# A change to a kernel

A Trainium2 kernel in raw Bass. Each change is traced through the code before it is run; then its result is given, and at the end why.

## The inputs

From the reference program:

~~~python
kernel_name = 'mk_xattn_ffn_d4_seqx_r8_9ecff3'
~~~

The reference program's inputs, by name, type and shape:

~~~text
x: float32 [16, 64, 128]
ctx_1024: float32 [16, 64, 128]
fside_1x16xSxS2_0: float32 [1, 16, 64, 64]
mask_BxS2_if0: int32 [16, 64]
mask_Bx1xSxS2_ik1: int32 [16, 1, 64, 64]
L0_xattn_Wq: float32 [128, 128]
L0_xattn_bq: float32 [128]
L0_xattn_Wk: float32 [128, 128]
L0_xattn_bk: float32 [128]
L0_xattn_Wv: float32 [128, 128]
L0_xattn_bv: float32 [128]
L0_xattn_Wo: float32 [128, 128]
L0_xattn_bo: float32 [128]
L0_ffn_gate_w: float32 [128, 8]
L0_ffn_gate_b: float32 [8]
L0_ffn_rw1: float32 [8, 128, 256]
L0_ffn_rb1: float32 [8, 256]
L0_ffn_rw2: float32 [8, 128, 256]
L0_ffn_rb2: float32 [8, 256]
L0_ffn_rw3: float32 [8, 256, 128]
L0_ffn_rb3: float32 [8, 128]
L0_ffn_sw1: float32 [2, 128, 256]
L0_ffn_sb1: float32 [2, 256]
L0_ffn_sw2: float32 [2, 128, 256]
L0_ffn_sb2: float32 [2, 256]
L0_ffn_sw3: float32 [2, 256, 128]
L0_ffn_sb3: float32 [2, 128]
L1_xattn_wqg: float32 [128]
L1_xattn_bqg: float32 [128]
L1_xattn_wkg: float32 [128]
L1_xattn_bkg: float32 [128]
L1_xattn_wvg: float32 [128]
L1_xattn_bvg: float32 [128]
L1_xattn_wql: float32 [128]
L1_xattn_bql: float32 [128]
L1_xattn_wkl: float32 [128]
L1_xattn_bkl: float32 [128]
L1_xattn_wvl: float32 [128]
L1_xattn_bvl: float32 [128]
L1_xattn_wp: float32 [128]
L1_xattn_bp: float32 [128]
L1_ffn_weight_q: int8 [128, 128]
L1_ffn_weight_scale: float32 [128]
L1_ffn_bias: float32 [128]
L2_xattn_Wk: float32 [128, 128]
L2_xattn_bk: float32 [128]
L2_xattn_Wv: float32 [128, 128]
L2_xattn_bv: float32 [128]
L2_xattn_Wq: float32 [128, 128]
L2_xattn_bq: float32 [128]
L2_xattn_Woff: float32 [80, 128]
L2_xattn_boff: float32 [80]
L2_xattn_Wo: float32 [128, 128]
L2_xattn_bo: float32 [128]
L2_ffn_scores: float32 [512, 8]
L2_ffn_expert_weights: float32 [512, 2]
L2_ffn_expert_indices: int32 [512, 2]
L2_ffn_w1: float32 [8, 128, 512]
L2_ffn_w2: float32 [8, 512, 128]
L2_ffn_bias: float32 [128]
L3_xattn_W_q: float32 [128, 128]
L3_xattn_b_q: float32 [128]
L3_xattn_W_k: float32 [128, 128]
L3_xattn_b_k: float32 [128]
L3_xattn_W_v: float32 [128, 128]
L3_xattn_b_v: float32 [128]
L3_xattn_W_o: float32 [128, 128]
L3_xattn_b_o: float32 [128]
L3_ffn_w_gate: float32 [384, 128]
L3_ffn_w_up: float32 [384, 128]
L3_ffn_w_down: float32 [128, 384]
~~~

## The kernel

This version passes the check below. Parts that the changes do not touch are left out, as marked.

~~~python
from contextlib import ExitStack
import numpy as np
import concourse.bass as bass
from concourse import mybir
P = 128
B, S, D = 16, 64, 128
T = B * S
NT = T // P
H, HD = 16, 8
NK = 5
NE, NSH, TOPK, FH = 8, 2, 2, 256
T2 = 512
I3 = 384
EPS = 1e-5
# ... lines 15 to 27 left out
NC_EXP = len(COLS)
# ... lines 29 to 31 left out
NQ = NE + NSH
ACT_BLOCKS = (1, 4, 7)
C_ID = 0
C_HM = C_ID + P
C_BIAS1 = C_HM + 4
C_LAST = C_BIAS1 + 1
# ... lines 38 to 79 left out
def build(nc, A, out):
    ctx = ExitStack()
    with ctx:
        def sb(name, shape, dt=F32):
            return ctx.enter_context(nc.sbuf_tensor(name, shape, dt))
        def sem(name):
            return ctx.enter_context(nc.semaphore(name))
        V, G, PE, AC = nc.vector, nc.gpsimd, nc.tensor, nc.scalar
        const = sb("const", [P, C_END])
        rows = sb("rows", [P, len(ROWS), D])
        cols = sb("cols", [P, NC_EXP + 4 * NQ + 2])
        mats = sb("mats", [P, len(MATS), D])
        woff = sb("woff", [P, 2, S])
        x_tm = sb("x_tm", [P, NT, D])
        h_tm = sb("h_tm", [P, NT, D])
        h_fm = sb("h_fm", [P, T])
        ctx_fm = sb("ctx_fm", [P, T])
        ctx_tm = sb("ctx_tm", [P, NT, D])
        stats = sb("stats", [P, NT, 6])
        mv = sb("mv", [P, NT, 2])
        rstd = sb("rstd", [P, NT])
# ... lines 101 to 104 left out
        ps = ctx.enter_context(nc.psum_tensor("ps", [P, 8, 512], F32))
# ... lines 106 to 112 left out
        ident = const[:, C_ID:C_ID + P]
        dve_chain, pool_chain = sem("dve_chain"), sem("pool_chain")
        chained = {"dve": 0, "pool": 0}
        def dve_link(ins):
            chained["dve"] += 1
            ins.then_inc(dve_chain, 1)
            V.wait_ge(dve_chain, chained["dve"])
# ... lines 120 to 127 left out
        x_in, const_in, ctxf_in, rest_in = [sem("x_in0"), sem("x_in1")], sem("const_in"), sem("ctxf_in"), sem("rest_in")
        cols_in, rows0_in = sem("cols_in"), sem("rows0_in")
        REST = 16 * 11
        moe0_in = sem("moe0_in")
        x_done = sem("x_done")
        hf_ready = sem("hf_ready")
        b3 = sb("b3", [NQ, D])
        gate_w = sb("gate_w", [P, NE])
        gate_b = sb("gate_b", [P, NE])
        w1 = weights[:, 0:NQ * FH].rearrange("p (e h) -> p e h", e=NQ)
        w2 = weights[:, NQ * FH:2 * NQ * FH].rearrange("p (e h) -> p e h", e=NQ)
        w3 = weights[:, 2 * NQ * FH:3 * NQ * FH].rearrange("p (e k d) -> p e k d", e=NQ, k=2)
        block = ctx.enter_context(nc.Block())
        first_mats = 4
        mats0_in = sem("mats0_in")
        @block.sync
        def _(sp):
            x_rows = A["x"].rearrange("(j p) d -> p j d", p=P)
            for k in range(2):
                sp.dma_start(x_tm[:, 4 * k:4 * k + 4], x_rows[:, 4 * k:4 * k + 4]).then_inc(x_in[k], 16)
            sp.dma_start(const[:], A["const"]).then_inc(const_in, 16)
            sp.dma_start(cols[:], A["cols"]).then_inc(cols_in, 16)
# ... lines 150 to 152 left out
            sp.dma_start(w1, A["moe0_w1"]).then_inc(moe0_in, 16)
            sp.dma_start(w2, A["moe0_w2"]).then_inc(moe0_in, 16)
            sp.dma_start(w3, A["moe0_w3"]).then_inc(moe0_in, 16)
            sp.dma_start(b3[:], A["moe0_b3"]).then_inc(moe0_in, 16)
            sp.dma_start(gate_w[:], A["gate_w"]).then_inc(moe0_in, 16)
            sp.dma_start(gate_b[:], A["gate_b"].partition_broadcast(P)).then_inc(moe0_in, 16)
# ... lines 159 to 163 left out
        def _(act):
            act.dma_start(mats[:, 0:first_mats], A["mats"][:, 0:first_mats]).then_inc(mats0_in, 16)
            act.dma_start(ctx_fm[:], A["ctx_fm"]).then_inc(ctxf_in, 16)
        cleared = sem("cleared")
        TABLE_SET, V4_CLEAR, KV_CLEAR, AB_CLEAR, V4_CLEAR_AGAIN = 1, 2, 3, 4, 5
        table = sb("table", [P, 2])
        @block.gpsimd
        def _(pool):
            G.memset(table[:], 1.0).then_inc(cleared, 1)
            G.memset(v4[:], 0.0).then_inc(cleared, 1)
        n_sub, n_fm = [0], [0]
        stat_ready, std_ready, tr_ready = sem("var"), sem("std"), sem("hT")
        shift_ready, h_first, h_rest = sem("shift"), sem("h_first"), sem("h_rest")
        shift = sb("shift", [P, NT])
# ... lines 178 to 180 left out
        def layernorm(feature_major=True, between=None):
# ... lines 182 to 185 left out
            def _(dve):
# ... lines 187 to 195 left out
                V.tensor_scalar(rstd[:], mv[:, :, 1], EPS, None, ALU.add).then_inc(stat_ready, 1)
# ... lines 197 to 207 left out
            def _(act):
                if n == 0:
                    act.wait_ge(cleared, TABLE_SET)
                AC.activation(table[:, 1:2], table[:, 0:1], ACT.Sqrt)
                act.wait_ge(stat_ready, n + 1)
                AC.activation(rstd[:], rstd[:], ACT.Sqrt).then_inc(std_ready, 1)
                act.wait_ge(shift_ready, n + 1)
                for j in range(ON_DVE, NT):
                    ins = AC.activation(h_tm[:, j, :], x_tm[:, j, :], ACT.Identity, bias=shift[:, j:j + 1],
                                        scale=rstd[:, j:j + 1])
# ... lines 218 to 220 left out
                if feature_major:
                    for k in range(2):
                        act.wait_ge(tr_ready, 2 * nf + k + 1)
                        AC.activation(h_fm[:, 512 * k:512 * k + 512], ps[:, 4 + k, :], ACT.Copy)\
                            .then_inc(hf_ready, 1)
            if feature_major:
                @block.tensor
                def _(pe):
                    if n == 0:
                        pe.wait_ge(const_in, 16)
                    for k in range(2):
                        if k == 0:
                            pe.wait_ge(h_first, n + 1)
                        else:
                            pe.wait_ge(h_rest, 2 * n + 2)
                        for j in range(4):
# ... lines 237 to 242 stand in the diff
            dve_link(ins)
        def wait_h_tm(eng):
            eng.wait_ge(h_first, n_sub[0])
            eng.wait_ge(h_rest, 2 * n_sub[0])
        def wait_h_fm(eng, half=1):
            eng.wait_ge(hf_ready, 2 * n_fm[0] - 1 + half)
# ... lines 249 to 251 left out
        SCALE = 1.0 / float(np.sqrt(np.float32(HD)))
# ... lines 253 to 256 left out
        bias = arena[:, 8192:9216]
# ... lines 258 to 261 left out
        def keys_values(n, layer, wk, wv, bq, bk, bv, masked, work, banks, ready, keys=None):
            s = lambda name: sem(f"{layer}_{name}")
# ... lines 264 to 300 left out
            def spread_values(act, parts=range(4)):
                act.wait_ge(v_sb, 5 if masked else 4)
                act.wait_ge(cleared, V4_CLEAR_AGAIN if masked else V4_CLEAR)
# ... lines 304 to 313 left out
            def _(pe):
                ready(pe)
                if layer == "L0":
# ... lines 317 to 335 left out
            def _(act):
                ready(act)
                act.wait_ge(cols_in, 16)
                for k in range(0 if keys else 2):
                    act.wait_ge(k_ps, k + 1)
                    AC.activation(k_fm[:, 512 * k:512 * k + 512], ps[:, 6 + k, :], ACT.Identity,
                                  bias=col(bk)).then_inc(k_sb, 1)
            @block.vector
            def _(dve):
                ready(dve)
                dve.wait_ge(const_in, 16)
                dve.wait_ge(cols_in, 16)
# ... lines 348 to 354 stand in the diff
                kx_ready, vx_ready, bq_ok, v_sb = prepared
            s = lambda name: sem(f"{layer}_{name}")
            bo_added = s("bo_added")
# ... lines 358 to 362 left out
            q_ps, q_sb = (s("q_ps"), s("q_sb")) if masked else (l0_q_ps, l0_q_sb)
            q_ok, mx_ready, clean = (s("q_ok"), s("max"), s("clean")) if masked else (None, None, None)
# ... lines 365 to 367 left out
            of_ready, y_ready, y_added = s("o_fm"), s("y"), s("y_added")
            if masked:
                @block.tensor
                def _(pe):
                    pe.wait_ge(x_done, n)
                    for k in range(2):
                        wait_h_fm(pe, k)
                        PE.matmul(ps[:, 6 + k, :], mat(wq), h_fm[:, 512 * k:512 * k + 512],
                                  start=True, stop=True).then_inc(q_ps, 1)
                @block.scalar
                def _(act):
                    act.wait_ge(bq_ok, 1)
                    for k in range(2):
                        act.wait_ge(q_ps, k + 1)
                        AC.activation(q_fm[:, 512 * k:512 * k + 512], ps[:, 6 + k, :], ACT.Identity,
                                      bias=bqs[:, 1:2]).then_inc(q_sb, 1)
# ... lines 384 to 389 left out
            else:
                @block.gpsimd
                def _(pool):
                    wait_h_tm(pool)
                    pool.wait_ge(rows0_in, 16)
                    pool.wait_ge(v_sb, 4)
                    G.tensor_tensor(x_tm[:], x_tm[:], over(row(bo), 1, NT), ALU.add).then_inc(bo_added, 1)
            @block.tensor
            def _(pe):
                pe.wait_ge(q_ok if masked else q_sb, 1)
                pe.wait_ge(kx_ready, 1)
                def scores(t):
                    if t == NT // 2:
                        pe.wait_ge(q_ok if masked else q_sb, 2)
# ... lines 404 to 418 left out
                def transposes(j):
                    pe.wait_ge(clean if masked else exp_ready, j + 1)
                    if j == 0 and not masked:
                        pe.wait_ge(v_sb, 4)
                    for k in range(2):
                        if j >= 1:
                            pe.wait_ge(pt_ready, 2 * (j - 1) + k + 1)
                        for c in range(4):
                            ins = PE.transpose(ps[:, 4 + k, 128 * c:128 * c + 128],
                                               prob[j % 3][:, (4 * k + c) * 128:(4 * k + c + 1) * 128], ident)
# ... lines 429 to 446 left out
                for t in range(NT + 3):
                    if t + 1 < NT:
                        scores(t + 1)
                    if 0 <= t - 1 < NT and not masked:
# ... lines 451 to 453 left out
                    if 0 <= t - 1 < NT and masked:
                        transposes(t - 1)
                    if 0 <= t - 3 < NT:
                        j = t - 3
                        pe.wait_ge(of_ready, j + 1)
                        if j >= 1:
# ... lines 460 to 465 stand in the diff
                    if t < NT:
                        act.wait_ge(sub_ready, t + 1)
                        AC.activation(prob[t % 3], prob[t % 3], ACT.Exp).then_inc(exp_ready, 1)
                    if 0 <= t - 1 < NT:
                        j = t - 1
                        if j >= 2:
                            act.wait_ge(o_ready, j - 1)
                        for k in range(2):
# ... lines 474 to 479 stand in the diff
                    wait_h_tm(pool)
                    pool.wait_ge(rest_in, REST)
                    pool_link(G.tensor_tensor(x_tm[:], x_tm[:], over(row(bo), 1, NT), ALU.add))
                    for j in range(NT):
                        pool.wait_ge(mx_ready, j + 1)
                        pr3 = prob[j % 3].rearrange("p (h k) -> p h k", h=H)
                        G.tensor_tensor(pr3, pr3, over(mx[:, j % 2], 2, S), ALU.subtract).then_inc(sub_ready, 1)
            @block.vector
            def _(dve):
                if masked:
                    guard_queries(dve, 0)
                    dve.wait_ge(bm_ready, NT)
                for t in range(NT + 5):
                    if t < NT:
# ... lines 494 to 499 left out
                        if masked:
# ... lines 501 to 509 left out
                        else:
# ... lines 511 to 516 left out
                            for g in range(2):
                                dve.wait_ge(dve_chain, marks[g])
                                V.tensor_tensor(pr[:, g::2], sc[g], over(mx4[:, g::2], 3, S), ALU.subtract)\
# ... lines 520 to 522 left out
                    if t == 0 and masked:
                        guard_queries(dve, 1)
                    if 0 <= t - 1 < NT and masked:
# ... lines 526 to 528 left out
                    if 0 <= t - 3 < NT:
                        j = t - 3
                        dve.wait_ge(o_ready, j + 1)
                        if masked:
                            dve_link(V.tensor_scalar(rb, ps[:, 6, 128:256], 1.0, None, ALU.max))
                            V.reciprocal(rb, rb).then_inc(rb_ready, 1)
                        else:
                            V.reciprocal(rb, ps[:, 6, 128:256]).then_inc(rb_ready, 1)
                        dve.wait_ge(rb_ready, j + 1)
                        V.tensor_tensor(o_fm[:, j * P:j * P + P], ps[:, 6, 0:128], rb, ALU.mult).then_inc(of_ready, 1)
                    if 0 <= t - 4 < NT:
                        j = t - 4
                        if j == 0 and not masked:
                            dve.wait_ge(bo_added, 1)
                        dve.wait_ge(y_ready, j + 1)
                        V.tensor_tensor(x_tm[:, j], x_tm[:, j], ps[:, 7, 0:128], ALU.add).then_inc(y_added, 1)
# ... lines 545 to 551 stand in the diff
            k_ps, k_sb, kx_ready = s("k_ps"), s("k_sb"), s("kx")
            v_ps, v_sb, vx_ready, bq_ok = s("v_ps"), s("v_sb"), s("vx"), s("bq")
            vdup = arena[:, 7168:9216].rearrange("p (i b e) -> p i b e", i=4, b=4)
            v_banks = (2, 3, 4, 5)
            @block.tensor
            def _(pe):
                pe.wait_ge(mats0_in, 16)
                pe.wait_ge(ctxf_in, 16)
                for k in range(2):
                    PE.matmul(ps[:, 6 + k, :], mat("L0_xattn_Wk"), ctx_fm[:, 512 * k:512 * k + 512],
                              start=True, stop=True).then_inc(k_ps, 1)
            def keep_keys(act):
                act.wait_ge(cols_in, 16)
                for k in range(2):
                    act.wait_ge(k_ps, k + 1)
                    AC.activation(k_fm[:, 512 * k:512 * k + 512], ps[:, 6 + k, :], ACT.Identity,
                                  bias=col("L0_xattn_bk")).then_inc(k_sb, 1)
            layernorm(between=keep_keys)
            @block.tensor
            def _(pe):
# ... lines 572 to 581 left out
                for k in range(2):
                    wait_h_fm(pe, k)
                    PE.matmul(ps[:, 6 + k, :], mat("L0_xattn_Wq"), h_fm[:, 512 * k:512 * k + 512],
# ... lines 585 to 588 left out
            def _(act):
                act.wait_ge(bq_ok, 1)
                for k in range(2):
                    act.wait_ge(l0_q_ps, k + 1)
                    AC.activation(q_fm[:, 512 * k:512 * k + 512], ps[:, 6 + k, :], ACT.Identity,
                                  bias=bqs[:, 0:1], scale=SCALE).then_inc(l0_q_sb, 1)
                AC.activation(table[:, 1:2], table[:, 0:1], ACT.Exp)
                act.wait_ge(cleared, V4_CLEAR)
                for part in range(4):
                    h2, par = part // 2, part % 2
                    r = slice(64 * h2, 64 * h2 + 64)
                    c0 = (par * 2 + h2) * HD
                    for g in range(4):
# ... lines 602 to 604 left out
                        ins = AC.activation(dst, src, ACT.Copy)
                    ins.then_inc(vx_ready, 1)
            @block.vector
            def _(dve):
                dve.wait_ge(const_in, 16)
                dve.wait_ge(cols_in, 16)
                V.tensor_scalar(bqs[:, 0:1], col("L0_xattn_bq"), SCALE, None, ALU.mult).then_inc(bq_ok, 1)
                for k in range(2):
                    dve.wait_ge(k_sb, k + 1)
                    src = k_fm[:, 512 * k:512 * k + 512].rearrange("p (b k) -> p b k", b=8)
                    for h in range(4):
                        ins = V.tensor_scalar(kx[:, 8 * k:8 * k + 8, h], src, const[:, C_HM + h:C_HM + h + 1], None, ALU.mult)
                    ins.then_inc(kx_ready, 1)
                dve.wait_ge(rows0_in, 16)
                for g in range(4):
                    dve.wait_ge(v_ps, g + 1)
                    V.tensor_tensor(vdup[:, g], ps[:, v_banks[g], :].rearrange("p (b e) -> p b e", b=4),
                                    over(row("L0_xattn_bv"), 1, 4), ALU.add).then_inc(v_sb, 1)
# ... lines 623 to 630 stand in the diff
            by_ps = s("bias_ps")
            up_ps, silu_ok, glu_ok, y_ps, y_added = s("up_ps"), s("silu"), s("glu"), s("y_ps"), s("y_added")
            lin_ps = s("lin_ps")
# ... lines 634 to 638 left out
            m8 = arena[:, 320:328]
            back = arena[:, 328:336]
            gates = arena[:, 336:336 + NT * NQ].rearrange("p (j e) -> p j e", j=NT)
# ... lines 642 to 648 stand in the diff
                return cols[:, i:i + 1]
            def pick_first(src, dst):
                dve_link(V.tensor_reduce(m8, src, AX.X, ALU.max))
                dve_link(V.tensor_tensor(t2, src, over(m8, 2, NE), ALU.is_equal))
                dve_link(V.tensor_tensor(t2, t2, over(back, 1, NT), ALU.mult))
                dve_link(V.tensor_reduce(m8, t2, AX.X, ALU.max))
                dve_link(V.tensor_tensor(dst, t2, over(m8, 2, NE), ALU.is_equal))
            def logits(dve):
                dve.wait_ge(lg_ps, 1)
# ... lines 658 to 660 left out
                V.tensor_tensor(t1, lg, over(m8, 2, NE), ALU.subtract).then_inc(shifted, 1)
            def probabilities(dve):
                dve.wait_ge(powered, 1)
                dve_link(V.tensor_reduce(m8, pr, AX.X, ALU.add))
                dve_link(V.reciprocal(m8, m8))
                dve_link(V.tensor_tensor(pr, pr, over(m8, 2, NE), ALU.mult))
                pick_first(pr, first)
            def second(dve):
                dve_link(V.scalar_tensor_tensor(out=t1, in0=first, scalar=-2.0, in1=pr, op0=ALU.mult, op1=ALU.add))
                dve_link(V.tensor_tensor(lg, first, pr, ALU.mult))
# ... lines 671 to 693 stand in the diff
                    if u >= 2:
                        pe.wait_ge(y_added, u - 1)
                    for t in range(4):
                        for k in range(2):
# ... lines 698 to 714 stand in the diff
                                ins = PE.transpose(ps[0:NQ, 6 + k, P * j:P * j + P], gates[:, 4 * k + j, :], ident)
                            ins.then_inc(gT_ps, 1)
                        pe.wait_ge(gT_ok, 2)
                        for k in range(2):
                            for j in range(4):
                                ins = PE.matmul(ps[:, 6 + k, P * j:P * j + P],
# ... lines 721 to 743 stand in the diff
                def accumulate(u):
# ... lines 745 to 750 stand in the diff
                    for t in range(4):
                        j = 4 * half + t
                        ins = V.scalar_tensor_tensor(out=x_tm[:, j], in0=ps[:, 4 + u % 2, P * t:P * t + P],
                                                     scalar=gates[:, j, e:e + 1], in1=x_tm[:, j],
                                                     op0=ALU.mult, op1=ALU.add)
                    ins.then_inc(y_added, 1)
                for u, (e, half) in enumerate(units):
                    for k in range(2):
                        dve.wait_ge(lin_ps, 2 * u + k + 1)
                        dve.wait_ge(silu_ok, 2 * u + k + 1)
                        if u >= 2:
# ... lines 762 to 775 stand in the diff
                                                     ps[:, 6 + k, :].rearrange("p (j d) -> p j d", j=4), ALU.add))
                    if u >= 2:
                        accumulate(u - 2)
                    if u == 8:
                        input_scales(dve)
                accumulate(len(units) - 2)
                dve.wait_ge(y_added, len(units) - 1)
                all_stats(range(4))
                accumulate(len(units) - 1)
# ... lines 785 to 790 stand in the diff
        scales_ok, wq_ok, wT_ps, wT_ok = (sem("scales"), sem("ffn3_w"), sem("ffn3_wT_ps"),
                                                    sem("ffn3_wT"))
        blocks = wn[:].rearrange("p c (g i) -> p (c g) i", i=32)
        wsc, winv = sb("wsc", [P, 36]), sb("winv", [P, 36])
        @block.sync
        def _(sp):
            for i, name in enumerate(("w_gate", "w_up")):
                sp.dma_start(wn[:, 3 * i:3 * i + 3, :], A[name].rearrange("(c p) i -> p c i", p=P)).then_inc(rest_in, 16)
            sp.dma_start(wn[:, 6:9, :], A["w_down"].rearrange("p (c i) -> p c i", c=3)).then_inc(rest_in, 16)
        def input_scales(dve):
# ... lines 801 to 803 left out
            V.reciprocal(winv[:], wsc[:]).then_inc(scales_ok, 1)
# ... lines 805 to 808 left out
            V.reciprocal(sinv[:], sign[:]).then_inc(scales_ok, 1)
        @block.gpsimd
        def _(pool):
            pool.wait_ge(scales_ok, 1)
            pool_link(G.tensor_tensor(blocks, blocks, over(winv[:], 2, 32), ALU.mult))
            pool_link(G.tensor_scalar(blocks, blocks, MAGIC, -MAGIC, ALU.add, ALU.add))
            G.tensor_tensor(blocks, blocks, over(wsc[:], 2, 32), ALU.mult).then_inc(wq_ok, 1)
# ... lines 816 to 818 left out
        picks_ok = sem("picks_ok")
        kv_ps, kv_ok, steps_ok = sem("def_kv_ps"), sem("def_kv"), sem("def_ctx_steps")
# ... lines 821 to 823 left out
        def _(sp):
            sp.dma_start(wq8[:], A["wq8"]).then_inc(rest_in, 16)
            sp.dma_start(l2buf[:, 0:26 * P], A["picks"]).then_inc(rest_in, 16)
            for b in range(2):
                sp.dma_start(mask_sb[S * b:S * b + S],
                             A["mask"].rearrange("(j b) s -> b j s", b=2)[b].partition_broadcast(S)).then_inc(rest_in, 16)
# ... lines 830 to 832 left out
        kg_ok, vg_ok = sem("chan_k"), sem("chan_v")
        @block.gpsimd
        def _(pool):
# ... lines 836 to 841 left out
            G.tensor_tensor(steps[:, :, 1:S], ctx_b[:, :, 1:S], ctx_b[:, :, 0:S - 1], ALU.subtract).then_inc(steps_ok, 1)
# ... lines 843 to 853 left out
        def _(act):
            act.wait_ge(cols_in, 16)
            act.wait_ge(ctxf_in, 16)
# ... lines 857 to 864 stand in the diff
                       .rearrange("p a b -> p (a b)"), 1, 2)
            first = const[0:1, C_FIRST:C_FIRST + P]
            pe.wait_ge(steps_ok, 2)
            for bank in banks:
                if bank >= 2:
                    pe.wait_ge(kv_ok, 2 * (bank - 1))
                at_ps = ps[:, 6 + bank % 2, :]
                PE.matmul(at_ps.rearrange("p (j c) -> p j c", j=2), first, bkv, start=True, stop=False)
                for i in range(2):
                    j = 2 * bank + i
# ... lines 875 to 877 left out
        def keys_values_l2_blocks(act, banks):
            act.wait_ge(cleared, KV_CLEAR)
            for bank in banks:
                act.wait_ge(kv_ps, bank + 1)
                for b in range(2):
                    r = slice(S * b, S * b + S)
                    for v in range(2):
                        src = ps[r, 6 + bank % 2, :].rearrange("p (j v h d) -> p j v h d", j=2, v=2, h=H)[:, :, v]
                        ins = AC.activation(kv[r, 2 * bank:2 * bank + 2, :, v, b, :], src, ACT.Copy)
                    ins.then_inc(kv_ok, 1)
        def channel_attention(n):
            s = lambda name: sem(f"chan_{name}")
# ... lines 890 to 899 left out
            def _(dve):
                wait_h_tm(dve)
                for i, name in enumerate(("g", "l")):
                    dve_link(V.tensor_tensor(qa[:, i], h_tm[:], over(row(f"L1_xattn_wq{name}"), 1, NT), ALU.mult))
                    V.tensor_tensor(qa[:, i], qa[:, i], over(row(f"L1_xattn_bq{name}"), 1, NT), ALU.add)\
                        .then_inc(q_ok, 1)
                dve_link(V.tensor_tensor(x_tm[:], x_tm[:], over(row("L1_xattn_bp"), 1, NT), ALU.add))
# ... lines 907 to 940 left out
            def _(dve):
                for i in range(sets):
# ... lines 943 to 947 left out
                    V.tensor_tensor(at[:, mi].rearrange("p (b m) e -> p b m e", b=2), sc,
                                    over(pair(m32[:, mi]), 3, 32), ALU.subtract).then_inc(sub_ok, 1)
# ... lines 950 to 969 left out
            def _(act):
                for k, (bank, c0, c1) in enumerate(weight_banks):
                    act.wait_ge(wT_ps, k + 1)
                    AC.activation(wT[:, c0:c1, :].rearrange("p c k -> p (c k)"), ps[:, bank, 0:P * (c1 - c0)], ACT.Copy)\
                        .then_inc(wT_ok, 1)
                for i in range(sets):
                    act.wait_ge(sub_ok, i + 1)
                    AC.activation(at[:, B * i:B * i + B], at[:, B * i:B * i + B], ACT.Exp,
                                  scale=float(D) ** -0.5).then_inc(e_ok, 1)
                keys_values_l2_blocks(act, (0, 1))
# ... lines 980 to 982 left out
        l3_keys = (sem("L3_k_ps"), sem("L3_k_sb"))
        def int8_linear(n):
            s = lambda name: sem(f"int8_{name}")
# ... lines 986 to 1035 left out
            def _(act):
                keys_values_l2_blocks(act, (2, 3))
                act.wait_ge(xT_ps, 1)
                AC.activation(xT, ps[:, 0, :].bitcast(BF16), ACT.Copy).then_inc(xT_ok, 1)
        int8_linear(3)
        def deformable(n):
            s = lambda name: sem(f"def_{name}")
# ... lines 1043 to 1072 left out
            units = [(hg, half) for hg in range(4) for half in range(2)]
# ... lines 1074 to 1122 left out
            def keep_edge(act, g):
                act.wait_ge(edge_ps, g + 1)
                AC.activation(edge[:, 2 * g:2 * g + 2].rearrange("p g i c -> p i g c"),
                              ps[:, 3, 0:320].rearrange("p (i g c) -> p i g c", i=4, g=2), ACT.Identity,
                              bias=const[:, C_LAST:C_LAST + 1], scale=-0.5).then_inc(edge_ok, 1)
            def keep_positions(act, k):
                hg, c = MOVES[k]
                act.wait_ge(mv_ps, k + 1)
                AC.activation(ixm[:, hg, c], ps[:, 3, c], ACT.Identity, bias=const[:, C_BIAS1:C_BIAS1 + 1]).then_inc(ix_ok, 1)
            @block.scalar
            def _(act):
                AC.activation(warm, const[:, C_BIAS1:C_BIAS1 + 1], ACT.Exp)
                for k in range(2):
                    act.wait_ge(q_ps, k + 1)
                    AC.activation(q_fm[:, 512 * k:512 * k + 512], ps[:, 6 + k, :], ACT.Identity,
                                  bias=col("L2_xattn_bq")).then_inc(q_sb, 1)
                for g in range(2):
                    act.wait_ge(off_ps, g + 1)
                    AC.activation(off[g], ps[:, 2 + g, :], ACT.Identity,
                                  bias=cols[:, NC_EXP + 4 * NQ + g:NC_EXP + 4 * NQ + g + 1]).then_inc(off_sb, 1)
                    if g == 0:
                        for k in range(2):
                            act.wait_ge(l3_keys[0], k + 1)
                            AC.activation(k_fm[:, 512 * k:512 * k + 512], ps[:, k, :], ACT.Identity,
                                          bias=col("L3_xattn_b_k")).then_inc(l3_keys[1], 1)
            def positions(eng, E, link, g, pairs, done):
# ... lines 1149 to 1152 left out
                eng.wait_ge(off_sb, g + 1)
                eng.wait_ge(scales_ok, 2)
# ... lines 1155 to 1174 left out
                E.tensor_tensor(parts[g][:, 2, c], t, parts[g][:, 1, c], ALU.subtract).then_inc(done, 1)
# ... lines 1176 to 1180 left out
            def weigh(eng, E, link, hg):
                eng.wait_ge(p_ok, hg + 1)
                eng.wait_ge(v_ok, 4 * hg + 4)
# ... lines 1184 to 1190 left out
            def _(pool):
                positions(pool, G, pool_link, 0, slice(4, 8), parts1_ok)
                positions(pool, G, pool_link, 1, slice(0, 8), parts1_ok)
                for hg in range(3):
                    weigh(pool, G, pool_link, hg)
            @block.vector
            def _(dve):
                positions(dve, V, dve_link, 0, slice(0, 4), parts_ok)
                dve.wait_ge(qt_ps, 1)
                for c in range(4):
                    src = ps[:, c // 2, 256 * (c % 2):256 * (c % 2) + 256].rearrange("p (b h d) -> p h b d", b=2, h=H)
                    bias = over(row("L2_xattn_bq").rearrange("p (h d) -> p h d", h=H), 2, 2)
                    ins = V.tensor_tensor(qt[:, c], src, bias, ALU.add)
                ins.then_inc(qt_ok, 1)
            @block.tensor
            def _(pe):
                def broadcast(u, c):
                    hg, half = units[u]
# ... lines 1209 to 1218 left out
                def sample(w):
                    u, i = w // 2, w % 2
                    hg, half = units[u]
# ... lines 1222 to 1232 left out
                def turn(w):
                    pe.wait_ge(smp_ok, w + 1)
                    if w >= 1:
                        pe.wait_ge(prod_ok, w)
                        pe.wait_ge(v_ok, w)
                    for k in range(NK):
                        ins = PE.transpose(turned_ps[:, P * k:P * k + P], smp[:, w % 2, k, :], ident)
                    ins.then_inc(turned, 1)
# ... lines 1241 to 1278 left out
            def _(act):
                def spread_q(hg):
# ... lines 1281 to 1285 left out
                    AC.activation(dst, src, ACT.Copy, scale=qscale).then_inc(qx_ok, 1)
# ... lines 1287 to 1292 left out
                def other_side(u, c):
                    m = 10 * u + c
                    act.wait_ge(half_ok, on_act(m))
                    AC.activation(hat_rows(u, c), hat_rows(u, c), ACT.Relu, bias=one, scale=-1.0).then_inc(ramp_ok, 1)
# ... lines 1297 to 1299 left out
                def to_sbuf(w):
# ... lines 1301 to 1303 left out
                    AC.activation(smp[:, w % 2].rearrange("p k (b q) -> p b k q", b=2),
                                  ps[:, 4:6, 0:NK * S].rearrange("p b (k q) -> p b k q", k=NK), ACT.Copy).then_inc(smp_ok, 1)
                def keep_values(w):
# ... lines 1307 to 1311 left out
                    AC.activation(sv[:, hg % 2, 20 * jp:20 * jp + 20], turned_rows[:, :, 16:32], ACT.Copy).then_inc(v_ok, 1)
# ... lines 1313 to 1350 left out
            def _(dve):
# ... lines 1352 to 1380 left out
                def softmax(hg):
# ... lines 1382 to 1385 left out
                    V.tensor_tensor(v, v, over(ic(mx), 3, NK), ALU.subtract).then_inc(sc_ok, 1)
# ... lines 1387 to 1422 left out
        def _(pe):
            pe.wait_ge(picks_ok, 1)
        deformable(4)
        moe2_in = sem("moe2_in")
        BIAS_IN = 64 + 48
        bm_ready = sem("bias_seen")
# ... lines 1429 to 1432 left out
        def moe2(n, beside_experts, beside_gelu):
            s = lambda name: sem(f"moe2_{name}")
            up_ps, g_ok, y_ps, y_added, gates_ok = s("up_ps"), s("gelu"), s("y"), s("y_added"), s("gates")
# ... lines 1436 to 1441 left out
            def _(dve):
# ... lines 1443 to 1457 left out
                for e in range(NE):
                    dve.wait_ge(y_ps, e + 1)
                    if e >= 1:
                        dve.wait_ge(y_added, e)
# ... lines 1462 to 1465 left out
                    ins.then_inc(y_added, 1)
                    beside_experts(dve, e)
                dve.wait_ge(y_added, NE)
# ... lines 1469 to 1473 left out
            def _(pe):
                wait_h_fm(pe)
                pe.wait_ge(moe2_in, 64)
                def up(e):
                    for k in range(4):
                        if e >= 1:
                            pe.wait_ge(g_ok, 4 * (e - 1) + k + 1)
                        elif k >= 2:
                            pe.wait_ge(l3_v_sb, 4 if k == 2 else 3)
                        PE.matmul(ps[:, k, :], m2w1[:, e, P * k:P * k + P], h_fm[:, 0:T2], start=True, stop=True)\
                            .then_inc(up_ps, 1)
                def down(e):
                    pe.wait_ge(g_ok, 4 * e + 4)
                    if e >= 2:
                        pe.wait_ge(y_added, e - 1)
                    for j in range(4):
                        for k in range(4):
                            ins = PE.matmul(ps[:, 4 + e % 2, P * j:P * j + P], hid[:, e % 2, k, P * j:P * j + P],
                                            m2w2[:, e, k, :], start=(k == 0), stop=(k == 3))
                    ins.then_inc(y_ps, 1)
                up(0)
                for e in range(NE):
                    if e + 1 < NE:
                        up(e + 1)
                    down(e)
            @block.scalar
            def _(act):
                for e in range(NE):
                    if e >= 2:
                        act.wait_ge(y_ps, e - 1)
                    for k in range(4):
                        act.wait_ge(up_ps, 4 * e + k + 1)
                        AC.activation(hid[:, e % 2, k, :], ps[:, k, :], ACT.Gelu).then_inc(g_ok, 1)
                    beside_gelu(act, e)
        @block.sync
        def _(sp):
            sp.wait_ge(x_done, 2)
            sp.dma_start(m2w1, A["moe2_w1"]).then_inc(moe2_in, 16)
            sp.dma_start(m2w2, A["moe2_w2"]).then_inc(moe2_in, 16)
            sp.dma_start(idx[:], A["moe2_idx"]).then_inc(moe2_in, 16)
            sp.dma_start(gw[:], A["moe2_gw"]).then_inc(moe2_in, 16)
        @block.gpsimd
        def _(pool):
            pool.wait_ge(x_done, 5)
            G.memset(v4[:], 0.0).then_inc(cleared, 1)
        @block.sync
        def _(sp):
            sp.wait_ge(x_done, 5)
            sp.wait_ge(moe2_in, 64)
            sp.dma_start(masks, A["attn_mask"].rearrange("(j p) k -> p j k", p=P)).then_inc(moe2_in, 16)
            for b in range(2):
                sp.dma_start(bias[S * b:S * b + S].rearrange("p (h k) -> p h k", h=H),
                             A["attn_bias"].rearrange("h q k -> q h k")).then_inc(moe2_in, 16)
        def free_after_5(eng):
            eng.wait_ge(x_done, 5)
# ... lines 1529 to 1533 left out
        def beside_experts(dve, e):
# ... lines 1535 to 1552 left out
            if e in (4, 5, 6):
                if e == 6:
                    dve.wait_ge(l3[1], 4)
                for j in seen_order[3 * (e - 4):3 * (e - 3)]:
                    V.tensor_tensor(seen_bias[:, j], bias.rearrange("p (h k) -> p h k", h=H),
                                    over(most[:, j], 1, H), ALU.min).then_inc(bm_ready, 1)
# ... lines 1559 to 1564 left out
        def ffn3(n):
            s = lambda name: sem(f"ffn3_{name}")
# ... lines 1567 to 1572 left out
            up = arena[:, 0:3072]
# ... lines 1574 to 1595 left out
            def _(pe):
                def maximum(m):
                    pe.wait_ge(col_ok, m + 1)
                    PE.matmul(ps[:, 7, 0:P], amax.broadcast_to([P, P]), ident, start=True, stop=True).then_inc(all_ps, 1)
# ... lines 1600 to 1624 left out
            def _(act):
# ... lines 1626 to 1632 left out
                for c in range(NCH):
                    act.wait_ge(g_ok, c + 1)
                    AC.activation(chunk(sig, c), chunk(gate, c), ACT.Sigmoid, scale=scl[:, GT:GT + 1]).then_inc(sig_ok, 1)
# ... lines 1636 to 1725 left out
        def _(sp):
            for k in range(2):
                sp.wait_ge(halves_done, k + 1)
                sp.dma_start(out.rearrange("(j p) d -> p j d", p=P)[:, 4 * k:4 * k + 4], x_tm[:, 4 * k:4 * k + 4])\
                    .then_inc(out_done, 16)
            sp.wait_ge(out_done, 32)
def kernel(**inputs):
# ... lines 1733 to 1748 left out
    cols = np.concatenate(
# ... lines 1750 to 1783 left out
~~~

## The check

Each version is built for the chip and then run in the instruction-level simulator with its race detector on. The run must end, and the outputs must be finite and agree with the reference within bounds. A version can fail by a data race, a semaphore race, a deadlock, NaN or inf, wrong values, a read of memory that it has not written, or a refusal by the build. The simulator fills memory that was never written with NaN and refuses most reads of bytes that still belong to an earlier tile.

## Change 1, to the kernel above

~~~diff
--- before.py
+++ after.py
@@ -237,6 +237,52 @@
                             ins = PE.transpose(ps[:, 4 + k, 128 * j:128 * j + 128], h_tm[:, 4 * k + j, :], ident)
                         ins.then_inc(tr_ready, 1)
                 n_fm[0] += 1
+        half_var, half_std, half_shift, half_h = sem("half_var"), sem("half_std"), sem("half_shift"), sem("half_h")
+        half_hT, half_hfm = sem("half_hT"), sem("half_h_fm")
+        class HalfNorm:
+            count = 0
+            def __init__(self, k):
+                self.k, self.m = k, HalfNorm.count
+                HalfNorm.count += 1
+                self.tiles = range(4 * k, 4 * k + 4)
+                self.cols = slice(4 * k, 4 * k + 4)
+            def moments(self, dve):
+                for j in self.tiles:
+                    ins = V.bn_aggr(mv[:, j, :], stats[:, j, :])
+                dve_link(ins)
+                V.tensor_scalar(rstd[:, self.cols], mv[:, self.cols, 1], EPS, None, ALU.add).then_inc(half_var, 1)
+            def root(self, act):
+                AC.activation(table[:, 1:2], table[:, 0:1], ACT.Sqrt)
+                act.wait_ge(half_var, self.m + 1)
+                AC.activation(rstd[:, self.cols], rstd[:, self.cols], ACT.Sqrt).then_inc(half_std, 1)
+            def factors(self, dve):
+                dve.wait_ge(half_std, self.m + 1)
+                dve_link(V.reciprocal(rstd[:, self.cols], rstd[:, self.cols]))
+                V.scalar_tensor_tensor(out=shift[:, self.cols], in0=mv[:, self.cols, 0], scalar=-1.0,
+                                       in1=rstd[:, self.cols], op0=ALU.mult, op1=ALU.mult).then_inc(half_shift, 1)
+            def apply_on_act(self, act, tiles):
+                act.wait_ge(half_shift, self.m + 1)
+                for i in tiles:
+                    j = 4 * self.k + i
+                    AC.activation(h_tm[:, j, :], x_tm[:, j, :], ACT.Identity, bias=shift[:, j:j + 1],
+                                  scale=rstd[:, j:j + 1]).then_inc(half_h, 1)
+            def apply_on_dve(self, dve, tiles):
+                for i in tiles:
+                    j = 4 * self.k + i
+                    V.tensor_scalar(h_tm[:, j, :], x_tm[:, j, :], mv[:, j, 0:1], rstd[:, j:j + 1],
+                                    ALU.subtract, ALU.mult).then_inc(half_h, 1)
+            def wait(self, eng):
+                eng.wait_ge(half_h, 4 * self.m + 4)
+            def turn(self, pe, bank):
+                self.wait(pe)
+                for i in range(4):
+                    ins = PE.transpose(ps[:, bank, P * i:P * i + P], h_tm[:, 4 * self.k + i, :], ident)
+                ins.then_inc(half_hT, 1)
+            def keep_turned(self, act, bank):
+                act.wait_ge(half_hT, self.m + 1)
+                AC.activation(h_fm[:, 512 * self.k:512 * self.k + 512], ps[:, bank, :], ACT.Copy).then_inc(half_hfm, 1)
+            def wait_turned(self, eng):
+                eng.wait_ge(half_hfm, self.m + 1)
         def all_stats(tiles=range(NT)):
             for j in tiles:
                 ins = tile_stats(j)
@@ -348,7 +394,10 @@
                 V.tensor_scalar(bqs[:, int(masked):int(masked) + 1], col(bq), 1.0 if masked else SCALE, None,
                                 ALU.mult).then_inc(bq_ok, 1)
             return (kx_ready, vx_ready, bq_ok, guard), (evacuate, guard_keys, expand_keys, guard_values, spread_values, v_sb)
-        def attention(n, layer, wq, wo, bo, prepared, masked, bm_ready=None):
+        def nothing(eng, t):
+            pass
+        def attention(n, layer, wq, wo, bo, prepared, masked, bm_ready=None, beside_pe=nothing, beside_act=nothing,
+                      beside_dve=nothing):
             if masked:
                 kx_ready, vx_ready, bq_ok, guard = prepared
             else:
@@ -460,6 +509,7 @@
                             pe.wait_ge(y_added, j)
                         PE.matmul(ps[:, 7, 0:128], o_fm[:, j * P:j * P + P], mat(wo), start=True, stop=True)\
                             .then_inc(y_ready, 1)
+                    beside_pe(pe, t)
             @block.scalar
             def _(act):
                 for t in range(NT + 2):
@@ -474,6 +524,7 @@
                             act.wait_ge(ptT_ready, 2 * j + k + 1)
                             AC.activation(pT[j % 2][:, 512 * k:512 * k + 512], ps[:, 4 + k, :], ACT.Copy)\
                                 .then_inc(pt_ready, 1)
+                    beside_act(act, t)
             if masked:
                 @block.gpsimd
                 def _(pool):
@@ -545,7 +596,9 @@
                     if 0 <= t - 5 < NT:
                         dve.wait_ge(y_added, t - 4)
                         ins = tile_stats(t - 5)
-                dve_link(ins)
+                        if t - 5 in (3, 7):
+                            dve_link(ins)
+                    beside_dve(dve, t)
                 V.sem_inc(x_done, 1)
         def first_keys_values():
             s = lambda name: sem(f"L0_{name}")
@@ -623,8 +676,7 @@
             return kx_ready, vx_ready, bq_ok, v_sb
         l0_q_ps, l0_q_sb = sem("L0_q_ps"), sem("L0_q_sb")
         l0 = first_keys_values()
-        attention(0, "L0", "L0_xattn_Wq", "L0_xattn_Wo", "L0_xattn_bo", l0, False)
-        def moe0(n):
+        def moe0():
             s = lambda name: sem(f"moe0_{name}")
             lg_ps, gates_ok, gT_ps, gT_ok = s("logits"), s("gates"), s("gatesT"), s("gatesT_sb")
             shifted, powered = s("less_max"), s("exp")
@@ -642,7 +694,7 @@
             gT = arena[0:NQ, 512:512 + T]
             silu = arena[:, 2048:2048 + 1024].rearrange("p (k t) -> p k t", k=2)
             glu = arena[:, 4096:4096 + 2048].rearrange("p (i k t) -> p i k t", i=2, k=2)
-            units = [(e, half) for e in (*range(NE, NQ), *range(NE)) for half in range(2)]
+            units = [(e, half) for half in range(2) for e in range(NE, NQ)] + [(e, half) for e in range(NE) for half in range(2)]
             SHARED = 2 * NSH
             def bias_col(which, e, k):
                 i = NC_EXP + which * 2 * NQ + 2 * e + k
@@ -671,23 +723,39 @@
                 pick_first(t1, first)
                 dve_link(V.tensor_tensor(first, first, pr, ALU.mult))
                 V.tensor_tensor(gates[:, :, 0:NE], lg, first, ALU.add).then_inc(gates_ok, 1)
-            @block.tensor
-            def _(pe):
-                def up(u):
-                    e, half = units[u]
-                    if u < 2:
-                        wait_h_fm(pe, u)
-                    t = slice(512 * half, 512 * half + 512)
-                    for k in range(2):
-                        if u >= 1:
-                            pe.wait_ge(silu_ok, 2 * (u - 1) + k + 1)
-                        PE.matmul(ps[:, k, :], w1[:, e, P * k:P * k + P], h_fm[:, t], start=True, stop=True)\
-                            .then_inc(up_ps, 1)
-                    for k in range(2):
-                        if u >= 1:
-                            pe.wait_ge(glu_ok, 2 * (u - 1) + k + 1)
-                        PE.matmul(ps[:, 2 + k, :], w2[:, e, P * k:P * k + P], h_fm[:, t], start=True, stop=True)\
-                            .then_inc(lin_ps, 1)
+            def up(pe, u):
+                e, half = units[u]
+                t = slice(512 * half, 512 * half + 512)
+                for k in range(2):
+                    if u >= 1:
+                        pe.wait_ge(silu_ok, 2 * (u - 1) + k + 1)
+                    PE.matmul(ps[:, k, :], w1[:, e, P * k:P * k + P], h_fm[:, t], start=True, stop=True)\
+                        .then_inc(up_ps, 1)
+                for k in range(2):
+                    if u >= 1:
+                        pe.wait_ge(glu_ok, 2 * (u - 1) + k + 1)
+                    PE.matmul(ps[:, 2 + k, :], w2[:, e, P * k:P * k + P], h_fm[:, t], start=True, stop=True)\
+                        .then_inc(lin_ps, 1)
+            def silus(act, u):
+                e, half = units[u]
+                for k in range(2):
+                    act.wait_ge(up_ps, 2 * u + k + 1)
+                    if u >= 1:
+                        act.wait_ge(glu_ok, 2 * (u - 1) + k + 1)
+                    AC.activation(silu[:, k, :], ps[:, k, :], ACT.Silu, bias=bias_col(0, e, k)).then_inc(silu_ok, 1)
+            def up_first(pe):
+                pe.wait_ge(moe0_in, 96)
+                norms[0].wait_turned(pe)
+                up(pe, 0)
+            def silu_first(act):
+                silus(act, 0)
+            def rest(norms):
+                emit_tensor(norms)
+                emit_scalar()
+                emit_vector(norms)
+            def emit_tensor(norms):
+              @block.tensor
+              def _(pe):
                 def down(u):
                     e, half = units[u]
                     pe.wait_ge(glu_ok, 2 * u + 2)
@@ -698,17 +766,19 @@
                             ins = PE.matmul(ps[:, 4 + u % 2, P * t:P * t + P], glu[:, u % 2, k, P * t:P * t + P],
                                             w3[:, e, k, :], start=(k == 0), stop=(k == 1))
                     ins.then_inc(y_ps, 1)
-                pe.wait_ge(moe0_in, 96)
-                up(0)
-                up(1)
-                for j in range(NT):
-                    ins = PE.matmul(ps[:, 6, NE * j:NE * j + NE], h_fm[:, j * P:j * P + P], gate_w[:],
-                                    start=True, stop=True)
-                ins.then_inc(lg_ps, 1)
+                up(pe, 1)
+                norms[1].turn(pe, 5)
                 for u in range(len(units)):
+                    if u == 1:
+                        norms[1].wait_turned(pe)
                     if u >= 1 and u + 1 < len(units):
-                        up(u + 1)
-                    if u == SHARED:
+                        up(pe, u + 1)
+                    if u == 1:
+                        for j in range(NT):
+                            ins = PE.matmul(ps[:, 6, NE * j:NE * j + NE], h_fm[:, j * P:j * P + P], gate_w[:],
+                                            start=True, stop=True)
+                        ins.then_inc(lg_ps, 1)
+                    if u == SHARED + 1:
                         pe.wait_ge(gates_ok, 1)
                         for k in range(2):
                             for j in range(4):
@@ -721,23 +791,22 @@
                                                 gT[:, (4 * k + j) * P:(4 * k + j + 1) * P], b3[:], start=True, stop=True)
                             ins.then_inc(by_ps, 1)
                     down(u)
-            @block.scalar
-            def _(act):
+            def emit_scalar():
+              @block.scalar
+              def _(act):
                 for u, (e, half) in enumerate(units):
-                    for k in range(2):
-                        act.wait_ge(up_ps, 2 * u + k + 1)
-                        if u >= 1:
-                            act.wait_ge(glu_ok, 2 * (u - 1) + k + 1)
-                        AC.activation(silu[:, k, :], ps[:, k, :], ACT.Silu, bias=bias_col(0, e, k)).then_inc(silu_ok, 1)
-                    if u == 1:
+                    if u >= 1:
+                        silus(act, u)
+                    if u == 2:
                         act.wait_ge(shifted, 1)
                         AC.activation(pr, t1, ACT.Exp).then_inc(powered, 1)
-                    if u == SHARED + 1:
+                    if u == SHARED + 2:
                         for k in range(2):
                             act.wait_ge(gT_ps, k + 1)
                             AC.activation(gT[:, 512 * k:512 * k + 512], ps[0:NQ, 6 + k, :], ACT.Copy).then_inc(gT_ok, 1)
-            @block.vector
-            def _(dve):
+            def emit_vector(norms):
+              @block.vector
+              def _(dve):
                 V.tensor_scalar(back, const[:, C_IOTA:C_IOTA + NE], -1.0, float(NE), ALU.mult, ALU.add)
                 dve_link(V.memset(gates, 1.0 / NSH))
                 dve.wait_ge(moe0_in, 96)
@@ -745,6 +814,8 @@
                     e, half = units[u]
                     if u == SHARED:
                         dve.wait_ge(gates_ok, 1)
+                    if u == 1:
+                        dve.wait_ge(y_added, 1)
                     dve.wait_ge(y_ps, u + 1)
                     if u >= 2:
                         dve.wait_ge(y_added, u - 1)
@@ -762,14 +833,17 @@
                             dve.wait_ge(y_ps, u - 1)
                         V.scalar_tensor_tensor(out=glu[:, u % 2, k, :], in0=ps[:, 2 + k, :], scalar=bias_col(1, e, k),
                                                in1=silu[:, k, :], op0=ALU.add, op1=ALU.mult).then_inc(glu_ok, 1)
-                    if u == 1:
+                    if u == 0:
+                        norms[1].factors(dve)
+                        norms[1].apply_on_dve(dve, (0, 1))
+                    if u == 2:
                         logits(dve)
-                    if u == 2:
+                    if u == 3:
                         probabilities(dve)
-                    if u == 3:
+                    if u == 4:
                         second(dve)
-                    if u == SHARED + 1:
-                        dve.wait_ge(y_added, SHARED - 1)
+                    if u == SHARED + 2:
+                        dve.wait_ge(y_added, SHARED)
                         for k in range(2):
                             dve.wait_ge(by_ps, k + 1)
                             dve_link(V.tensor_tensor(x_tm[:, 4 * k:4 * k + 4], x_tm[:, 4 * k:4 * k + 4],
@@ -785,6 +859,7 @@
                 dve.wait_ge(y_added, len(units))
                 all_stats(range(4, NT))
                 V.sem_inc(x_done, 1)
+            return up_first, silu_first, rest
         wn = sb("wn", [P, 9, P])
         wT = sb("wT", [P, 9, P])
         halves_done = sem("halves_done")
@@ -857,8 +932,34 @@
             for i, name in enumerate(("g", "l")):
                 AC.activation(va[:, i], ctx_fm[:], ACT.Identity, bias=col(f"L1_xattn_bv{name}"),
                               scale=col(f"L1_xattn_wv{name}")).then_inc(vg_ok, 1)
-        layernorm()
-        moe0(1)
+        up_first, silu_first, moe0_rest = moe0()
+        norms = [HalfNorm(k) for k in range(2)]
+        def experts_pe(pe, t):
+            if t == NT + 1:
+                norms[0].turn(pe, 2)
+            if t == NT + 2:
+                up_first(pe)
+        def experts_act(act, t):
+            if t == NT - 1:
+                norms[0].root(act)
+            if t == NT + 1:
+                norms[0].apply_on_act(act, (2, 3))
+                norms[0].keep_turned(act, 2)
+                silu_first(act)
+                norms[1].root(act)
+                norms[1].apply_on_act(act, (2, 3))
+                norms[1].keep_turned(act, 5)
+        def experts_dve(dve, t):
+            if t == NT:
+                norms[0].moments(dve)
+            if t == NT + 1:
+                norms[0].factors(dve)
+                norms[0].apply_on_dve(dve, (0, 1))
+            if t == NT + 4:
+                norms[1].moments(dve)
+        attention(0, "L0", "L0_xattn_Wq", "L0_xattn_Wo", "L0_xattn_bo", l0, False, None, experts_pe, experts_act,
+                  experts_dve)
+        moe0_rest(norms)
         def keys_values_l2(pe, banks):
             wkv = mats[:, MATS.index("L2_xattn_Wk"):MATS.index("L2_xattn_Wk") + 2, :].rearrange("p a b -> p (a b)")
             bkv = over(rows[0:1, ROWS.index("L2_xattn_bk"):ROWS.index("L2_xattn_bk") + 2, :]
~~~

### Trace

**Step 1. Inventory, in diff order.**
- H1 adds `HalfNorm`. It touches semaphores `half_var/std/shift/h/hT/h_fm`, buffers `mv`, `rstd`, `shift`, `h_tm`, `h_fm`, `table`, and a PSUM bank passed in.
- H2-H4 give `attention` the hooks `beside_pe`, `beside_act` and `beside_dve`.
- H5 links stats only at tiles 3 and 7, then calls `beside_dve`.
- H6 removes the direct `attention(0, ...)` call; `moe0` now returns closures.
- H7 reorders `units` to (8,0),(9,0),(8,1),(9,1), then the routed experts with halves alternating.
- H8 lifts `up` and `silus` out of their blocks. `up_first` and `silu_first` do unit 0.
- H9 changes PE: `up(pe, 1)`, turn of half 1 in bank 5, logits at u=1, gate transposes at u=5.
- H10 changes ACT: Exp at u=2, gT copy at u=6.
- H11 changes `accumulate`: it adds `if u == 1: dve.wait_ge(y_added, 1)`.
- H12 moves the DVE hooks to u=0, 2, 3, 4, 6; the bias step waits `y_added >= SHARED`.
- H13 drops `layernorm()` and calls attention with hooks, then `moe0_rest(norms)`.

**Step 2. Names and counts.** `up_first` reads `norms[0]`, a variable of `build`, assigned before attention calls the hook. NT=8 gives PE t=0..10, ACT t=0..9, DVE t=0..12. Every hook index (PE 9, 10; ACT 7, 9; DVE 8, 9, 12) is in range. `HalfNorm.count` yields m=0 and m=1. The later `n_sub` and `n_fm` counts fall together with the removed layernorm, and `x_done` still gets one increment from each of attention and moe0.

**Step 3. Does the first half's norm deadlock?** ACT at t=7 finishes exp 7 and pT 6, then waits `half_var >= 1`. DVE at t=8 needs `o_ready >= 6` and `y_ready >= 5`. These rest on pT no later than tile 6, copied before `root`. DVE then does stats 3 with a link, and `moments`. DVE t=9 waits `half_std >= 1`, already reachable. ACT t=8 copies pT 7, and at t=9 waits `half_shift >= 1`. PE t=9 waits `half_h >= 4`, made of two ACT and two DVE increments. Lines 431-446, placing the output matmul, are left out; the printed waits show no cycle.

**Step 4. Can half 1's increments meet `half_h >= 4`?** ACT's half-1 applies come after `keep_turned(act, 2)`, which needs `half_hT >= 1`, so after the turn. DVE's come after glu of unit 0, which needs `lin_ps` from `up(0)`, also after the turn. The count 4 therefore has one meaning.

**Step 5. Banks.** Bank 2 takes the turn of half 0. The scores placement is left out, but the exps for all tiles were awaited by the transposes of tile 7, so DVE has finished with scores. `up(0)` writes bank 2 after `norms[0].wait_turned(pe)`, which follows ACT's read. Bank 5 takes half 1; ACT's pT read precedes its apply, hence `half_h >= 8`. `down(1)` writes bank 5 after `norms[1].wait_turned(pe)`. Bank 7 holds y(7) until DVE t=11; it is next written at u=5 after `gates_ok`.

**Step 6. Does `silu_first` overwrite live arena data?** `silu` is arena 2048:3072. ACT waits `up_ps >= 1`, issued after PE's y(7). The Trainium skill says matmuls complete in program order, so PE reads of prob, pT and `o_fm` are over. DVE's write of `o_fm` preceded y(7). After it DVE touches only bank 7, `x_tm` and stats.

**Step 7. Half 1.** DVE t=12 runs stats 7 with a link, then `moments`. ACT `root` passes at `half_var` 2. DVE u=0: glu(0) needs `lin_ps` 1, 2 and `silu_ok` 1, 2, then `factors` at `half_std` 2. PE `up(1)` needs `glu_ok` 2, then turns at `half_h` 8. ACT copies to `h_fm`. It runs through. Operands follow the legal forms: pointer scalars `[P,1]`, one PSUM input for each DVE op.

**Step 8. Router chain.** PE at u=1 does `up(2)` and logits. DVE iteration 2 gives `shifted`, ACT u=2 gives `powered`, DVE iteration 3 makes probabilities, iteration 4 gives `gates_ok`. PE u=5 waits for it after `up(6)`. ACT u=6 copies gT after silus(6), which needs only `up_ps` 14 and `glu_ok` 12. DVE iteration 6 gets `by_ps`. No cycle appears. The bias wait of 4 is met, since accumulates 0..3 were issued by iteration 5.

**Step 9. Is each residual accumulation ordered with the one before it on the same tiles?** `accumulate(u)` reads and writes `x_tm[:, j]`, j = 4*half + t, and waits `if u >= 2: dve.wait_ge(y_added, u - 1)`.
- In the old alternation, unit u reused unit u-2's tiles, and u-1 increments cover units 0..u-2.
- New u=0 and u=1 are both half 0. The new wait of 1 covers it.
- u=2 is (8,1), tiles 4..7. Nothing earlier wrote them in this phase apart from linked work.
- u=3 is (9,1), again tiles 4..7. It reads what unit 2 wrote, which needs `y_added >= 3`, but waits only `y_added >= 2`.
- u=4 is (0,0), needing unit 1: wait 3 suffices. u=5 is (0,1), needing unit 3 and receiving 4: suffices. From there the alternation holds to the last unit.

**Step 10. Does something else order unit 2 before unit 3?** `accumulate(2)` ends iteration 4, after `second(dve)`, so that iteration's `dve_link` calls come too early. Iteration 5 waits `lin_ps` 11, 12, `silu_ok` 11, 12 and `y_ps` 4, issues two glu ops without a link, and has no hook. Then `accumulate(3)` waits `y_ps >= 4`.
- `y_ps` 4 is `down(3)`, which waited `glu_ok` 8 and `y_added >= 2`.
- `lin_ps` 12 is `up(5)`, issued in PE trip u=4 before `down(4)`; only `down(4)` waits `y_added >= 3`.
- `silu_ok` 12 needs `up_ps` 12 and `glu_ok` 10, and those glu ops precede `accumulate(2)`.
None passes through unit 2's increment, the third. The Trainium skill (the VectorE page) says that the DRAIN does not make a same-engine read-after-write safe and that AWS's compiler treats one as needing a semaphore. The instructions lying between may protect the values in time, but they are no ordering wait. The read of `x_tm[:, 4]` to `x_tm[:, 7]` is thus unordered with the preceding writes.

**Step 11. Weighing.** Steps 3 to 8 found no cycle, bank conflict or stale operand in the printed lines. Step 9's missing order holds on every schedule: unit 3 of the shared experts updates the second half of `x_tm` without a wait on unit 2. The lines of `accumulate` are all printed, so no hidden wait can close it. The forecast is that the race detector reports a data race on `x_tm` in VectorE's accumulations; values would probably have come out right.

Verdict before the run: it fails with a data race (chance of passing: 7 in 100).

### Result

The version deadlocked.

~~~text
DeadlockException: Deadlock detected!
simulate(): machine quiescent with 44 timeline(s) still parked — deadlock:
  core 0 I-259: parked on SemWait { wait: SyncWait { sync_type: semaphore, id: 136, ant_name: Some("scales"), wait_mode: sem_ge_imm, wait_value: Some(1), wait_reg: None }, receive_overhead_ns: 35 }
  core 0 I-3677: parked on SemWait { wait: SyncWait { sync_type: semaphore, id: 110, ant_name: Some("x_done"), wait_mode: sem_ge_imm, wait_value: Some(2), wait_reg: None }, receive_overhead_ns: 0 }
  core 0 I-500: parked on SemWait { wait: SyncWait { sync_type: semaphore, id: 170, ant_name: Some("L0_y_added"), wait_mode: sem_ge_imm, wait_value: Some(1), wait_reg: None }, receive_overhead_ns: 29 }
[cut]
~~~

## Trying a fix

In the printed part of the cut message, I-259 is the pool's `pool.wait_ge(scales_ok, 1)`, I-3677 waits `x_done` 2, and I-500 waits `L0_y_added` 1. Change 1 moved the `attention(0, ...)` call below the pool block that waits for `scales`, so that wait now precedes the pool's bias add, the one that raises `bo_added`. VectorE at t=4 needs `bo_added` 1 before its first `y_added`; PE at t=4, j=1 waits for that count. But `scales` comes from `input_scales(dve)` at u=8, after attention. The cycle closes. A repair can emit the attention program before that pool block. Moving the call with its hooks also restores ACT's old order around `va`; `moe0_rest(norms)` can stay. Separately, `accumulate(3)` needs `y_added` 3 but waits 2, as step 9 found; that is mended too.

~~~diff
--- before.py
+++ after.py
@@ -815,6 +815,6 @@
                     if u == SHARED:
                         dve.wait_ge(gates_ok, 1)
-                    if u == 1:
-                        dve.wait_ge(y_added, 1)
+                    if u in (1, 3):
+                        dve.wait_ge(y_added, u)
                     dve.wait_ge(y_ps, u + 1)
                     if u >= 2:
@@ -861,4 +861,31 @@
                 V.sem_inc(x_done, 1)
             return up_first, silu_first, rest
+        up_first, silu_first, moe0_rest = moe0()
+        norms = [HalfNorm(k) for k in range(2)]
+        def experts_pe(pe, t):
+            if t == NT + 1:
+                norms[0].turn(pe, 2)
+            if t == NT + 2:
+                up_first(pe)
+        def experts_act(act, t):
+            if t == NT - 1:
+                norms[0].root(act)
+            if t == NT + 1:
+                norms[0].apply_on_act(act, (2, 3))
+                norms[0].keep_turned(act, 2)
+                silu_first(act)
+                norms[1].root(act)
+                norms[1].apply_on_act(act, (2, 3))
+                norms[1].keep_turned(act, 5)
+        def experts_dve(dve, t):
+            if t == NT:
+                norms[0].moments(dve)
+            if t == NT + 1:
+                norms[0].factors(dve)
+                norms[0].apply_on_dve(dve, (0, 1))
+            if t == NT + 4:
+                norms[1].moments(dve)
+        attention(0, "L0", "L0_xattn_Wq", "L0_xattn_Wo", "L0_xattn_bo", l0, False, None, experts_pe, experts_act,
+                  experts_dve)
         wn = sb("wn", [P, 9, P])
         wT = sb("wT", [P, 9, P])
@@ -933,31 +960,4 @@
                 AC.activation(va[:, i], ctx_fm[:], ACT.Identity, bias=col(f"L1_xattn_bv{name}"),
                               scale=col(f"L1_xattn_wv{name}")).then_inc(vg_ok, 1)
-        up_first, silu_first, moe0_rest = moe0()
-        norms = [HalfNorm(k) for k in range(2)]
-        def experts_pe(pe, t):
-            if t == NT + 1:
-                norms[0].turn(pe, 2)
-            if t == NT + 2:
-                up_first(pe)
-        def experts_act(act, t):
-            if t == NT - 1:
-                norms[0].root(act)
-            if t == NT + 1:
-                norms[0].apply_on_act(act, (2, 3))
-                norms[0].keep_turned(act, 2)
-                silu_first(act)
-                norms[1].root(act)
-                norms[1].apply_on_act(act, (2, 3))
-                norms[1].keep_turned(act, 5)
-        def experts_dve(dve, t):
-            if t == NT:
-                norms[0].moments(dve)
-            if t == NT + 1:
-                norms[0].factors(dve)
-                norms[0].apply_on_dve(dve, (0, 1))
-            if t == NT + 4:
-                norms[1].moments(dve)
-        attention(0, "L0", "L0_xattn_Wq", "L0_xattn_Wo", "L0_xattn_bo", l0, False, None, experts_pe, experts_act,
-                  experts_dve)
         moe0_rest(norms)
         def keys_values_l2(pe, banks):
~~~

The pool then adds the output bias before it waits for `scales`, so `bo_added` rises and attention can finish. `input_scales` is looked up only when `moe0_rest(norms)` runs, after its definition. The wait for 3 in `accumulate(3)` counts units 0 to 2, all issued already, so it closes the race without a cycle. The chief risk is a second race or a misplaced buffer among left-out lines, which the deadlock has hidden. Chance of passing: 77 in 100.

The patched version passed the check.

The run confirms that attention issued ahead of Pool's `scales` wait ends the deadlock; the patched version was not run on a chip. The patch cures the fault and keeps every part of the change except the place of the attention call. The new wait for 3 was not tested alone, so the run does not prove that the detector would have reported that race. ACT's old order returns only for attention: `silu_first(act)`, now ahead of the `va` block, replaces work that stood behind it.

## Why change 1 failed

A queue runs in the order in which the code issues its work: the Trainium skill (the PSUM page) gives GpSimdE a strict FIFO queue, and its page on hangs lists unsatisfiable semaphore waits as a cause. Before the change the `attention(0, ...)` call stood above the Pool block, so the bias add was queued first and nothing it fed was needed to reach it. A chip would hang too.

The trace in hindsight. Steps 3 and 8 closed the deadlock question too widely. Step 3 followed ACT, PE and DVE, but never Pool, and never tested `if j == 0 and not masked: dve.wait_ge(bo_added, 1)`. Step 1 recorded the moved call, yet step 2 checked only names and counts. Two printed blocks would have shown the cycle: `pool.wait_ge(scales_ok, 1)` and `if u == 8: input_scales(dve)`. Step 7's "It runs through" is false as well: DVE stops at attention's t=4 and never reaches t=12. Step 6's last sentence is too narrow: after y(7), `moments` at t=12 also writes `mv` and `rstd`. These are buffers of their own, so its finding on the arena is not touched. Step 11's "no cycle" fell with them.

The arithmetic of steps 9 and 10 holds on recount, and the patched version waits `u` for u=1 and u=3, which closes that gap. No run shows whether the detector would have reported the race, because the deadlock came first. It was wrong to rank that race first.

To carry over. When a call that emits engine blocks is moved past other blocks in raw Bass, list for every engine, Pool included, which work now queues behind which waits, and check that no such wait needs, in order to be met, anything that depends on the work queued behind it.
